# A change to a kernel

A Trainium2 kernel in raw Bass. Each change is traced through the code before it is run; then its result is given, and at the end why.

## The inputs

From the reference program:

~~~python
kernel_name = 'mk_flamingo_gated_d1_seqx_r8_20ba4e'
~~~

The reference program's inputs, by name, type and shape:

~~~text
x: float32 [1, 1024, 128]
ctx_768: float32 [1, 6404, 96]
g_xattn: float32 [1]
g_ffn: float32 [1]
L0_xattn_Wq: float32 [128, 128]
L0_xattn_bq: float32 [128]
L0_xattn_Wk: float32 [96, 128]
L0_xattn_bk: float32 [128]
L0_xattn_Wv: float32 [96, 128]
L0_xattn_bv: float32 [128]
L0_ffn_W1: float32 [8, 128, 512]
L0_ffn_b1: float32 [8, 512]
L0_ffn_W2: float32 [8, 512, 128]
L0_ffn_b2: float32 [8, 128]
L0_ffn_Wr: float32 [128, 8]
L0_ffn_br: float32 [8]
~~~

## The kernel

This version passes the check below. Parts that the changes do not touch are left out, as marked.

~~~python
from contextlib import ExitStack
import concourse.bass as bass
from concourse import mybir
F32 = mybir.dt.float32
F32R = mybir.dt.float32r
ALU = mybir.AluOpType
ACT = mybir.ActivationFunctionType
AX = mybir.AxisListType
P = 128
BANK = 512
BLOCK_TILES = [2, 3, 3]
NB = len(BLOCK_TILES)
FIRST_TILE = [sum(BLOCK_TILES[:b]) for b in range(NB)]
FFN_ORDER = [1, 0, 2]
# ... lines 15 to 20 stand in the diff
            soft1=14, soft2=15, soft3=16, turn_r=18, copy_r=19)
def attention_experts(nc, x, ctx, g_xattn, g_ffn, wq, bq, wk, bk, wv, bv, w1, b1, w2, b2, wr, br, out):
    _, NTOK, D = x.shape
    _, NKEY, C = ctx.shape
    HID = wq.shape[1]
    E, _, H = w1.shape
    NT = NTOK // P
    FULL = NKEY // P
    TAIL = NKEY - FULL * P
    NC = FULL + 1
    CA = C + 1
    NG = -(-NC // TRANSPOSE_GROUP)
    UNITS = -(-NC // 2)
    HC = H // P
    FU = E * HC
    SCALE = float(HID) ** -0.5
    MAXN = max(BLOCK_TILES) * P
    assert D == P and HID == P and sum(BLOCK_TILES) == NT and TAIL > 0 and C == 96
    xv = x.rearrange("a (p t) d -> p (a t) d", t=NT)
    outv = out.rearrange("a (p t) d -> p (a t) d", t=NT)
    ctxv = ctx[0, 0:FULL * P, :].rearrange("(p j) c -> p j c", j=FULL)
    def group_chunks(g):
# ... lines 43 to 60 stand in the diff
        def sem(name):
            return stack.enter_context(nc.semaphore(name))
        raw = sb("raw", [P, NC, C])
        ctx_hi = sb("ctx_hi", [P, NC * CA], F32R)
        ctx_lo = sb("ctx_lo", [P, NC * C], F32R)
        ctxT_hi = sb("ctxT_hi", [P, NC * P], F32R)
        ctxT_lo = sb("ctxT_lo", [P, NC * P], F32R)
        ch = ctx_hi[:, :].rearrange("p (j c) -> p j c", c=CA)
        cl = ctx_lo[:, :].rearrange("p (j c) -> p j c", c=C)
        w1_hi = ctxT_hi[:, 0:E * H]
        w1_lo = ctxT_lo[:, 0:E * H]
        w2_hi = ctx_hi[:, 0:E * H].rearrange("p (e c d) -> p e c d", e=E, d=D)
        w2_lo = ctx_lo[:, 0:E * H].rearrange("p (e c d) -> p e c d", e=E, d=D)
        w_raw = sb("w_raw", [P, W_RING, 2, H])
        ident = sb("ident", [P, P])
        wq_sb = sb("wq_sb", [P, HID])
# ... lines 77 to 85 stand in the diff
        tanh_g = sb("tanh_g", [P, 2])
        minus_half = sb("minus_half", [P, NT])
        earlier = sb("earlier", [P, E, E])
# ... lines 89 to 93 left out
        veps = sb("veps", [P, 2, NT])
        rstd = sb("rstd", [P, 2, NT])
# ... lines 96 to 98 left out
        q_hi = sb("q_hi", [CA, NTOK], F32R)
        q_lo = sb("q_lo", [C, NTOK], F32R)
        pmax = sb("pmax", [P, NT, NMAX])
        nmax = sb("nmax", [P, NT])
# ... lines 103 to 108 stand in the diff
        xT_hi = sb("xT_hi", [P, NTOK], F32R)
        xT_lo = sb("xT_lo", [P, NTOK], F32R)
        lg = sb("lg", [P, NT, E])
# ... lines 112 to 126 left out
        r_b = sb("r_b", [P, 2, MAXN])
# ... lines 128 to 131 left out
        ps = stack.enter_context(nc.psum_tensor("ps", [P, 8, BANK], F32))
        SPAIR = [ps[:, 0:2, :], ps[:, 2:4, :]]
        MPAIR = ps[:, 4:6, :]
        UB = [ps[:, 6, :], ps[:, 7, :]]
        small_in, x_in, w_consts_in = sem("small_in"), sem("x_in"), sem("w_consts_in")
        ctx_in = [sem(f"ctx_in{g}") for g in range(NG)]
# ... lines 138 to 148 stand in the diff
        u_copied, projected, resid_ready, logits_ready, soft_in, exp_ready = sem("u_copied"), sem("projected"), sem("resid_ready"), sem("logits_ready"), sem("soft_in"), sem("exp_ready")
        xT_lo_ready, routed_ready, r_turned, r_copied = sem("xT_lo_ready"), sem("routed_ready"), sem("r_turned"), sem("r_copied")
        w_hi_ready, w_lo_ready = sem("w_hi_ready"), sem("w_lo_ready")
        h_made, h_ready, h_lo_ready, h_used = sem("h_made"), sem("h_ready"), sem("h_lo_ready"), sem("h_used")
        r_spread, r_b_ready, y_scaled, y_added = sem("r_spread"), sem("r_b_ready"), sem("y_scaled"), sem("y_added")
        y_turned, result_ready = sem("y_turned"), sem("result_ready")
        dve_step = sem("dve_step")
        def width(b):
            return BLOCK_TILES[b] * P
        def tiles(b):
# ... lines 159 to 179 stand in the diff
            sync.dma_start(tok[:, :, :], xv).then_inc(x_in, 16)
            for g in range(NG):
                js = group_chunks(g)
                whole = min(js[-1] + 1, FULL)
# ... lines 184 to 189 stand in the diff
                slot, landed = w_raw[:, e % W_RING, :, :], w_in[e % W_RING]
                sync.dma_start(slot[:, 0, :], w1[e]).then_inc(landed, 16)
                sync.dma_start(slot[:, 1, :].rearrange("p (c d) -> p c d", d=D),
                               w2[e].rearrange("(c p) d -> p c d", p=P)).then_inc(landed, 16)
            for k, b in enumerate(FFN_ORDER):
                sync.wait_ge(result_ready, k + 1)
                sync.dma_start(outv[:, tiles(b), :], result[:, tiles(b), :]).then_inc(out_done, 16)
            sync.wait_ge(out_done, 16 * NB)
        @block.gpsimd
        def _(pool):
            steps = [0]
            def step(ins):
                steps[0] += 1
                ins.then_inc(pool_step, 1)
                pool.wait_ge(pool_step, steps[0])
            step(nc.gpsimd.memset(ident[:, :], 0.0))
# ... lines 206 to 220 stand in the diff
                                    base=0, pattern=[[1, E], [-1, E]], channel_multiplier=0)
            for half in range(2):
                step(nc.gpsimd.affine_select(out=sel_f, in_=sel_f, compare_op=ALU.not_equal,
# ... lines 224 to 243 stand in the diff
                b = FFN_ORDER[k]
                if e:
                    pool.wait_ge(y_scaled, k * E + e + 1)
                    if e > 1:
                        pool.wait_ge(y_added, k * (E - 1) + e - 1)
                    nc.gpsimd.tensor_tensor(acc[:, span(b)], acc[:, span(b)], y_r[:, e % 2, 0:width(b)],
                                            ALU.add).then_inc(y_added, 1)
            for e in range(E):
                pool.wait_ge(w_hi_ready, e + 1)
                nc.gpsimd.tensor_tensor(w1_lo[:, e * H:(e + 1) * H], w_raw[:, e % W_RING, 0, :],
                                        w1_hi[:, e * H:(e + 1) * H].bitcast(F32), ALU.subtract)
                nc.gpsimd.tensor_tensor(w2_lo[:, e, :, :].rearrange("p c d -> p (c d)"),
# ... lines 256 to 293 stand in the diff
                nc.scalar.copy(xT[:, span(b)], UB[0][:, 0:width(b)]).then_inc(x_copied, 1)
# ... lines 295 to 320 stand in the diff
                    act.wait_ge(ex_used, (b + 1) * UNITS)
                    nc.scalar.copy(u_sb[:, 0:n], UB[b % 2][0:CA, 0:n]).then_inc(u_copied, 1)
                if i == POST["turn"]:
                    act.wait_ge(x_turned, NB + b + 1)
                    nc.scalar.copy(xT[:, span(b)], UB[b % 2][:, 0:n])
                    nc.scalar.copy(xT_hi[:, span(b)], UB[b % 2][:, 0:n]).then_inc(x_copied, 1)
                if i == POST["soft2"]:
                    act.wait_ge(soft_in, b + 1)
                    nc.scalar.activation(le[:, tiles(b), :], ld[:, tiles(b), :], ACT.Exp).then_inc(exp_ready, 1)
                if i == POST["copy_r"]:
                    act.wait_ge(r_turned, b + 1)
                    nc.scalar.copy(rT[:, span(b)], UB[b % 2][0:2 * E, 0:n]).then_inc(r_copied, 1)
            for b in range(NB):
                n = width(b)
                for i in range(UNITS):
# ... lines 336 to 341 stand in the diff
                    scores = SPAIR[u % 2][:, 0:len(js), 0:n]
                    nc.scalar.activation(ex_pair(ex, u % P_RING, js, n), scores, ACT.Exp)
                    nc.scalar.activation(ex_pair(ex_hi, u % P_RING, js, n), scores, ACT.Exp).then_inc(ex_ready, 1)
                    if b:
                        post(b - 1, i)
            for k, b in enumerate(FFN_ORDER):
# ... lines 348 to 362 stand in the diff
                    nc.scalar.activation(hid(ex, u, n), src, ACT.Relu, bias=cols[:, i:i + 1])
                    nc.scalar.activation(hid(ex_hi, u, n), src, ACT.Relu, bias=cols[:, i:i + 1]).then_inc(h_ready, 1)
                    if k == 0:
                        post(NB - 1, i)
        @block.vector
        def _(dve):
            steps = [0]
            def step(ins):
                steps[0] += 1
                ins.then_inc(dve_step, 1)
                dve.wait_ge(dve_step, steps[0])
            def statistics(which, b):
                for t in range(BLOCK_TILES[b]):
                    last = nc.vector.bn_stats(stats[:, which, FIRST_TILE[b] + t, :], tok[:, FIRST_TILE[b] + t, :])
                step(last)
                for t in range(BLOCK_TILES[b]):
                    last = nc.vector.bn_aggr(mv[:, which, FIRST_TILE[b] + t, :], stats[:, which, FIRST_TILE[b] + t, :])
                step(last)
                nc.vector.tensor_scalar(veps[:, which, tiles(b)], mv[:, which, tiles(b), 1], EPS, None,
                                        ALU.add).then_inc(var_ready, 1)
            def normalize(which, b):
                dve.wait_ge(rstd_ready, which * NB + b + 1)
                for t in range(FIRST_TILE[b], FIRST_TILE[b] + BLOCK_TILES[b]):
# ... lines 386 to 414 stand in the diff
                                        negate=True).then_inc(nmax_ready, 1)
            def row_max(b):
# ... lines 417 to 447 stand in the diff
                nt = BLOCK_TILES[b]
                bank = UB[b % 2]
                if i == POST["residual"]:
                    dve.wait_ge(projected, b + 1)
                    proj = bank[:, 0:nt * (HID + 1)].rearrange("p (t h) -> p t h", h=HID + 1)
                    step(nc.vector.reciprocal(rsum[:, ts], proj[:, :, HID]))
                    dve.wait_ge(tanh_ready, 1)
                    step(nc.vector.tensor_scalar(gsum[:, ts], rsum[:, ts], tanh_g[:, 0:1], None, ALU.mult))
                    for t in range(nt):
                        ft = FIRST_TILE[b] + t
# ... lines 458 to 462 left out
                if i == POST["normalize"]:
                    normalize(1, b)
                if i == POST["split"]:
                    dve.wait_ge(x_copied, NB + b + 1)
                    nc.vector.tensor_tensor(xT_lo[:, span(b)], xT[:, span(b)], xT_hi[:, span(b)].bitcast(F32),
# ... lines 468 to 474 stand in the diff
                    nc.vector.tensor_tensor(ld[:, ts, :], lg[:, ts, :],
                                            lmax[:, ts].unsqueeze(2).to_broadcast([P, nt, E]),
                                            ALU.subtract).then_inc(soft_in, 1)
                    own = lg[:, ts, :].unsqueeze(3).to_broadcast([P, nt, E, E])
# ... lines 479 to 487 left out
                if i == POST["soft3"]:
# ... lines 489 to 496 left out
                    step(nc.vector.reciprocal(pinv[:, ts], psumw[:, ts]))
                    step(nc.vector.tensor_tensor(routed[:, ts, :], picked[:, ts, :],
                                                 pinv[:, ts].unsqueeze(2).to_broadcast([P, nt, E]), ALU.mult))
                    step(nc.vector.tensor_copy(r_hi[:, ts, :], routed[:, ts, :]))
# ... lines 501 to 532 stand in the diff
                dve.wait_ge(h_used, k * FU + (e + 1) * HC)
                dve.wait_ge(r_b_ready, k * E + e + 1)
                if e > 2 or (k and e > 0):
# ... lines 536 to 539 left out
                nc.vector.scalar_tensor_tensor(out=dst, in0=MPAIR[:, e % 2, 0:n],
                                               scalar=cols[:, E * HC + e:E * HC + e + 1],
                                               in1=r_b[:, e % 2, 0:n], op0=ALU.add, op1=ALU.mult).then_inc(y_scaled, 1)
            def finish_block(k):
                b = FFN_ORDER[k]
                dve.wait_ge(y_turned, k + 1)
                nt = BLOCK_TILES[b]
# ... lines 547 to 569 stand in the diff
                    if k == 0:
                        post(NB - 1, i)
            scale_output(NB - 1, E - 1)
            finish_block(NB - 1)
# ... lines 574 to 590 stand in the diff
                for t in range(BLOCK_TILES[b]):
                    last = nc.tensor.transpose(bank[:, t * P:(t + 1) * P], norm[:, FIRST_TILE[b] + t, :], ident[:, :])
# ... lines 593 to 599 stand in the diff
                pe.wait_ge(q_copied, b + 1)
# ... lines 601 to 620 stand in the diff
                    ft = FIRST_TILE[b] + t
                    last = nc.tensor.matmul(MPAIR[C:CA, 0, t * P:(t + 1) * P], nmax[:, ft:ft + 1], ident[:, :],
                                            start=True, stop=True)
                last.then_inc(max_row, 1)
            def q_chain(b):
                if b > 0:
                    pe.wait_ge(qk_copied, b)
# ... lines 628 to 653 stand in the diff
                n = width(b)
# ... lines 655 to 662 stand in the diff
                    dst = SPAIR[u % 2][:, k, 0:n]
                    keys = slice(j * P, (j + 1) * P)
                    nc.tensor.matmul(dst, ctxT_hi[0:CA, keys], q_hi[:, span(b)], start=True, stop=False)
                    nc.tensor.matmul(dst, ctxT_hi[0:C, keys], q_lo[:, span(b)], start=False, stop=False)
                    last = nc.tensor.matmul(dst, ctxT_lo[0:C, keys], q_hi[0:C, span(b)], start=False, stop=True)
                last.then_inc(scores_ready, 1)
            def values(b, i):
                u = b * UNITS + i
                n = width(b)
                js = unit_chunks(i)
                dst = UB[b % 2]
                pe.wait_ge(lo_ready, u + 1)
                if b == 0:
                    g = js[-1] // TRANSPOSE_GROUP
# ... lines 677 to 682 stand in the diff
                    nc.tensor.matmul(dst[0:CA, 0:n], ch[:, j, :], hi, start=(j == 0), stop=False)
                    nc.tensor.matmul(dst[0:C, 0:n], cl[:, j, :], hi, start=False, stop=False)
                    last = nc.tensor.matmul(dst[0:CA, 0:n], ch[:, j, :], lo, start=False, stop=(j == NC - 1))
                last.then_inc(ex_used, 1)
            def post(b, i):
                n, nt = width(b), BLOCK_TILES[b]
# ... lines 689 to 694 stand in the diff
                    last.then_inc(projected, 1)
                if i == POST["turn"]:
                    turn_x(1, b, bank)
                if i == POST["logits"]:
                    pe.wait_ge(x_copied, NB + b + 1)
                    for t in range(nt):
                        ft = FIRST_TILE[b] + t
                        last = nc.tensor.matmul(bank[:, t * E:(t + 1) * E], xT[:, ft * P:(ft + 1) * P], wr_sb[:, :],
                                                start=True, stop=True)
                    last.then_inc(logits_ready, 1)
                if i == POST["turn_r"]:
# ... lines 706 to 709 left out
                    last.then_inc(r_turned, 1)
# ... lines 711 to 722 left out
            def hidden(k, i):
# ... lines 724 to 726 left out
                if i % HC == 0:
# ... lines 728 to 733 left out
                    if k * E + e >= 1:
                        pe.wait_ge(r_b_ready, k * E + e)
                    nc.tensor.matmul(UB[1][:, 0:n], sel[:, e, :], rT[:, span(b)], start=True, stop=True).then_inc(r_spread, 1)
# ... lines 737 to 742 left out
                nc.tensor.matmul(dst, w1_lo[:, rows_], xT_hi[:, span(b)], start=False, stop=True).then_inc(h_made, 1)
            def expert_out(k, i):
                b, u = FFN_ORDER[k], k * FU + i
                n = width(b)
                e, c = divmod(i, HC)
                pe.wait_ge(h_lo_ready, u + 1)
                if c == 0 and k * E + e >= 2:
                    pe.wait_ge(y_scaled, k * E + e - 1)
                dst = MPAIR[:, e % 2, 0:n]
                hi, lo = hid(ex_hi, u, n), hid(ex_lo, u, n)
                nc.tensor.matmul(dst, w2_hi[:, e, c, :], hi, start=(c == 0), stop=False)
                nc.tensor.matmul(dst, w2_hi[:, e, c, :], lo, start=False, stop=False)
                nc.tensor.matmul(dst, w2_lo[:, e, c, :], hi, start=False, stop=(c == HC - 1)).then_inc(h_used, 1)
            def turn_output(k):
# ... lines 757 to 760 left out
                    pe.wait_ge(result_ready, k)
                for t in range(BLOCK_TILES[b]):
# ... lines 763 to 769 stand in the diff
                    if k == 0:
# ... lines 771 to 778 stand in the diff
        'L0_ffn_br']
_OUTS = [((1, 1024, 128), 'float32')]
# ... lines 781 to 798 left out
~~~

## The check

Each version is built for the chip and then run in the instruction-level simulator with its race detector on. The run must end, and the outputs must be finite and agree with the reference within bounds. A version can fail by a data race, a semaphore race, a deadlock, NaN or inf, wrong values, a read of memory that it has not written, or a refusal by the build. The simulator fills memory that was never written with NaN and refuses most reads of bytes that still belong to an earlier tile.

## Change 1, to the kernel above

~~~diff
--- before.py
+++ after.py
@@ -15,6 +15,8 @@
 TRANSPOSE_GROUP = 8
 LAG = 2
 P_RING = 3
+H_LAG = 3
+H_RING = 2 * P_RING
 W_RING = 2
 EPS = 1e-5
 POST = dict(u_copy=3, project=5, residual=6, normalize=8, turn=10, split=11, logits=13,
@@ -43,18 +45,19 @@
         return range(g * TRANSPOSE_GROUP, min((g + 1) * TRANSPOSE_GROUP, NC))
     def unit_chunks(i):
         return range(2 * i, min(2 * i + 2, NC))
-    def max_slots(b):
-        n, wide = BLOCK_TILES[b], NKEY // (2 * BANK)
-        last = NKEY - wide * 2 * BANK
-        assert last <= BANK
-        slots = [((t,), 2 * BANK * w, BANK, w) for w in range(wide) for t in range(n)]
-        slots += [(tuple(range(t, min(t + 2, n))), 2 * BANK * wide, last, wide) for t in range(0, n, 2)]
-        return slots
-    NMAX = NKEY // (2 * BANK) + 1
-    SLOTS = [max_slots(b) for b in range(NB)]
+    NMAX = -(-NKEY // BANK)
+    SLOTS = [[(t, w * BANK, min(BANK, NKEY - w * BANK), w) for w in range(NMAX) for t in range(n)]
+             for n in BLOCK_TILES]
     SLOTS_BEFORE = [sum(len(s) for s in SLOTS[:b]) for b in range(NB)]
-    FIRST_SLOT_UNIT = 1
     MAX_ROW_UNIT = UNITS - 2
+    def slots_at(b, i):
+        if b + 1 == NB or i >= MAX_ROW_UNIT - 2:
+            return []
+        n = len(SLOTS[b + 1])
+        return range(i * n // (MAX_ROW_UNIT - 2), (i + 1) * n // (MAX_ROW_UNIT - 2))
+    def split_unit(e):
+        last_chunk = ((e + 1) * H - 1) // C
+        return last_chunk // 2
     with ExitStack() as stack:
         def sb(name, shape, dt=F32):
             return stack.enter_context(nc.sbuf_tensor(name, shape, dt))
@@ -77,9 +80,10 @@
         wk_sb = sb("wk_sb", [CA, HID])
         wkT = sb("wkT", [HID, CA])
         wv_sb = sb("wv_sb", [CA, HID + 1])
-        NROW = E * HC + E + 1
+        NROW = E * HC + E
         rows = sb("rows", [NROW, P])
         cols = sb("cols", [P, NROW])
+        bq_sb = sb("bq_sb", [P, 1])
         wr_sb = sb("wr_sb", [P, E])
         br_sb = sb("br_sb", [P, E])
         gates = sb("gates", [P, 2])
@@ -103,6 +107,7 @@
         ex = sb("ex", [P, P_RING, 2 * MAXN])
         ex_hi = sb("ex_hi", [P, P_RING, 2 * MAXN], F32R)
         ex_lo = sb("ex_lo", [P, P_RING, 2 * MAXN], F32R)
+        ctxT_f = ex[:, :, :].rearrange("p r n -> p (r n)")
         u_sb = sb("u_sb", [CA, MAXN])
         rsum = sb("rsum", [P, NT])
         gsum = sb("gsum", [P, NT])
@@ -138,11 +143,13 @@
         w_in = [sem(f"w_in{r}") for r in range(W_RING)]
         out_done = sem("out_done")
         ident_ready, pad_zeroed, ones_ready, sel_ready, pool_step = sem("ident_ready"), sem("pad_zeroed"), sem("ones_ready"), sem("sel_ready"), sem("pool_step")
+        column_ready = sem("column_ready")
         small_turned, small_copied, tanh_ready = sem("small_turned"), sem("small_copied"), sem("tanh_ready")
+        rows_turned, rows_copied, psum_ones = sem("rows_turned"), sem("rows_copied"), sem("psum_ones")
         var_ready, rstd_ready, norm_ready = sem("var_ready"), sem("rstd_ready"), sem("norm_ready")
         x_turned, x_copied = sem("x_turned"), sem("x_copied")
         q_made, q_copied, qk_made, qk_copied, q_lo_ready = sem("q_made"), sem("q_copied"), sem("qk_made"), sem("qk_copied"), sem("q_lo_ready")
-        ctx_turned, ctxT_hi_ready, ctxT_lo_ready = sem("ctx_turned"), sem("ctxT_hi_ready"), sem("ctxT_lo_ready")
+        ctx_turned, ctxT_hi_ready, ctxT_f_ready, ctxT_lo_ready = sem("ctx_turned"), sem("ctxT_hi_ready"), sem("ctxT_f_ready"), sem("ctxT_lo_ready")
         ctx_hi_ready, ctx_lo_ready = sem("ctx_hi_ready"), sem("ctx_lo_ready")
         max_scores, max_reduced, nmax_ready, max_row, row_ready = sem("max_scores"), sem("max_reduced"), sem("nmax_ready"), sem("max_row"), sem("row_ready")
         scores_ready, ex_ready, lo_ready, ex_used = sem("scores_ready"), sem("ex_ready"), sem("lo_ready"), sem("ex_used")
@@ -159,21 +166,15 @@
             return slice(FIRST_TILE[b], FIRST_TILE[b] + BLOCK_TILES[b])
         def span(b):
             return slice(FIRST_TILE[b] * P, (FIRST_TILE[b] + BLOCK_TILES[b]) * P)
-        def max_pair(b, s):
-            return SPAIR[1] if b == 0 and s % 2 else MPAIR
-        def slots_at(b, i):
-            if b + 1 == NB:
-                return []
-            s = i - FIRST_SLOT_UNIT
-            return [s] if 0 <= s < len(SLOTS[b + 1]) else []
-        assert all(len(SLOTS[b + 1]) + FIRST_SLOT_UNIT < MAX_ROW_UNIT for b in range(NB - 1))
+        def flat(pair):
+            return pair.rearrange("p k n -> p (k n)")
         assert POST["copy_r"] < UNITS
         def bank_of_hidden(u):
             return ps[:, u % 4, :]
         def ex_pair(buf, slot, chunks, n):
             return buf[:, slot, 0:len(chunks) * n].rearrange("p (k n) -> p k n", n=n)
         def hid(buf, u, n):
-            return buf[:, u % P_RING, 0:n]
+            return buf[:, :, :].rearrange("p r n -> p (r n)")[:, (u % H_RING) * MAXN:(u % H_RING) * MAXN + n]
         block = stack.enter_context(nc.Block())
         @block.sync
         def _(sync):
@@ -184,6 +185,14 @@
                 sync.dma_start(raw[:, js[0]:whole, :], ctxv[:, js[0]:whole, :]).then_inc(ctx_in[g], 16)
             sync.wait_ge(pad_zeroed, 1)
             sync.dma_start(raw[0:TAIL, FULL, :], ctx[0, FULL * P:NKEY, :]).then_inc(ctx_in[NG - 1], 16)
+            sync.dma_start(wv_sb[0:C, 0:HID], wv).then_inc(w_consts_in, 16)
+            sync.dma_start(wv_sb[C:CA, 0:HID], bv.rearrange("(a h) -> a h", a=1)).then_inc(w_consts_in, 16)
+            sync.dma_start(wr_sb[:, :], wr).then_inc(w_consts_in, 16)
+            sync.dma_start(br_sb[:, :], br.rearrange("(a e) -> a e", a=1).partition_broadcast(P)).then_inc(w_consts_in, 16)
+            sync.dma_start(gates[:, 0:1], g_xattn.rearrange("(a e) -> a e", a=1).partition_broadcast(P)).then_inc(w_consts_in, 16)
+            sync.dma_start(gates[:, 1:2], g_ffn.rearrange("(a e) -> a e", a=1).partition_broadcast(P)).then_inc(w_consts_in, 16)
+            sync.dma_start(rows[0:E * HC, :], b1.rearrange("e (c p) -> (e c) p", p=P)).then_inc(w_consts_in, 16)
+            sync.dma_start(rows[E * HC:NROW, :], b2).then_inc(w_consts_in, 16)
             for e in range(E):
                 if e >= W_RING:
                     sync.wait_ge(w_lo_ready, e - W_RING + 1)
@@ -206,15 +215,41 @@
             nc.gpsimd.affine_select(out=ident[:, :], in_=ident[:, :], compare_op=ALU.not_equal, fill=1.0,
                                     base=0, pattern=[[-1, P]], channel_multiplier=1).then_inc(ident_ready, 1)
             nc.gpsimd.memset(raw[:, FULL, :], 0.0).then_inc(pad_zeroed, 1)
-            nc.gpsimd.memset(minus_half[:, :], -0.5)
-            step(nc.gpsimd.memset(wv_sb[:, HID:HID + 1], 0.0))
-            step(nc.gpsimd.memset(wv_sb[C:CA, HID:HID + 1], 1.0))
-            step(nc.gpsimd.memset(ctxT_hi[C:CA, 0:NKEY].bitcast(F32), 1.0))
+            step(nc.gpsimd.memset(minus_half[:, :], -0.5))
+            def inverse_deviation(k):
+                which, b = k // NB, k % NB
+                pool.wait_ge(var_ready, k + 1)
+                nc.gpsimd.tensor_tensor(rstd[:, which, tiles(b)], veps[:, which, tiles(b)],
+                                        minus_half[:, tiles(b)], ALU.pow).then_inc(rstd_ready, 1)
+            inverse_deviation(0)
+            last = (NG - 1) * TRANSPOSE_GROUP * P
+            pool.wait_ge(rstd_ready, 1)
+            step(nc.gpsimd.memset(ctxT_hi[C:CA, last:NKEY].bitcast(F32), 1.0))
             step(nc.gpsimd.memset(ctxT_hi[C:CA, NKEY:NC * P].bitcast(F32), 0.0))
             nc.gpsimd.memset(ch[:, 0:FULL, C].bitcast(F32), 1.0)
             step(nc.gpsimd.memset(ch[:, FULL, C:CA].bitcast(F32), 0.0))
             nc.gpsimd.memset(ch[0:TAIL, FULL, C:CA].bitcast(F32), 1.0).then_inc(ones_ready, 1)
             pool.wait_ge(ones_ready, 1)
+            for g in range(NG):
+                js = group_chunks(g)
+                w = len(js) * P
+                pool.wait_ge(ctxT_f_ready, g + 1)
+                nc.gpsimd.tensor_tensor(ctxT_lo[0:C, js[0] * P:js[0] * P + w],
+                                        ctxT_f[0:C, g % 2 * TRANSPOSE_GROUP * P:g % 2 * TRANSPOSE_GROUP * P + w],
+                                        ctxT_hi[0:C, js[0] * P:js[0] * P + w].bitcast(F32),
+                                        ALU.subtract).then_inc(ctxT_lo_ready, 1)
+                if g + 1 < NB:
+                    inverse_deviation(g + 1)
+            for g in range(NG):
+                js = group_chunks(g)
+                pool.wait_ge(ctx_hi_ready, g + 1)
+                nc.gpsimd.tensor_tensor(cl[:, js[0]:js[-1] + 1, :], raw[:, js[0]:js[-1] + 1, :],
+                                        ch[:, js[0]:js[-1] + 1, 0:C].bitcast(F32),
+                                        ALU.subtract).then_inc(ctx_lo_ready, 1)
+            pool.wait_ge(ctx_lo_ready, NG)
+            step(nc.gpsimd.memset(wv_sb[:, HID:HID + 1], 0.0))
+            nc.gpsimd.memset(wv_sb[C:CA, HID:HID + 1], 1.0).then_inc(column_ready, 1)
+            pool.wait_ge(column_ready, 1)
             nc.gpsimd.memset(earlier[:, :, :], 1.0)
             step(nc.gpsimd.memset(sel_f, 0.0))
             nc.gpsimd.affine_select(out=earlier[:, :, :], in_=earlier[:, :, :], compare_op=ALU.is_gt, fill=0.0,
@@ -224,20 +259,6 @@
                                              fill=1.0, base=-E * half, pattern=[[-1, E], [0, P]],
                                              channel_multiplier=1))
             nc.gpsimd.tensor_copy(sel[:, :, :], sel_f).then_inc(sel_ready, 1)
-            def inverse_deviation(k):
-                which, b = k // NB, k % NB
-                pool.wait_ge(var_ready, k + 1)
-                nc.gpsimd.tensor_tensor(rstd[:, which, tiles(b)], veps[:, which, tiles(b)],
-                                        minus_half[:, tiles(b)], ALU.pow).then_inc(rstd_ready, 1)
-            inverse_deviation(0)
-            for g in range(NG):
-                js = group_chunks(g)
-                pool.wait_ge(ctx_hi_ready, g + 1)
-                nc.gpsimd.tensor_tensor(cl[:, js[0]:js[-1] + 1, :], raw[:, js[0]:js[-1] + 1, :],
-                                        ch[:, js[0]:js[-1] + 1, 0:C].bitcast(F32),
-                                        ALU.subtract).then_inc(ctx_lo_ready, 1)
-                if g + 1 < NB:
-                    inverse_deviation(g + 1)
             for b in range(NB - 1):
                 inverse_deviation(NB + b)
             def add_output(k, e):
@@ -256,38 +277,35 @@
                                         w_raw[:, e % W_RING, 1, :],
                                         w2_hi[:, e, :, :].rearrange("p c d -> p (c d)").bitcast(F32),
                                         ALU.subtract).then_inc(w_lo_ready, 1)
-                if e == 1:
-                    inverse_deviation(2 * NB - 1)
-                if e >= 2:
-                    add_output(0, e - 2)
-            for e in range(E - 2, E):
-                add_output(0, e)
-            for k in range(1, NB):
+            inverse_deviation(2 * NB - 1)
+            for k in range(NB):
                 for e in range(E):
                     add_output(k, e)
         @block.scalar
         def _(act):
-            act.dma_start(rows[0:E * HC, :], b1.rearrange("e (c p) -> (e c) p", p=P)).then_inc(small_in, 16)
-            act.dma_start(rows[E * HC:E * HC + E, :], b2).then_inc(small_in, 16)
-            act.dma_start(rows[E * HC + E:NROW, :], bq.rearrange("(a h) -> a h", a=1)).then_inc(small_in, 16)
             act.dma_start(wk_sb[0:C, :], wk).then_inc(small_in, 16)
             act.dma_start(wk_sb[C:CA, :], bk.rearrange("(a h) -> a h", a=1)).then_inc(small_in, 16)
-            act.dma_start(wq_sb[:, :], wq).then_inc(w_consts_in, 16)
-            act.dma_start(wv_sb[0:C, 0:HID], wv).then_inc(w_consts_in, 16)
-            act.dma_start(wv_sb[C:CA, 0:HID], bv.rearrange("(a h) -> a h", a=1)).then_inc(w_consts_in, 16)
-            act.dma_start(wr_sb[:, :], wr).then_inc(w_consts_in, 16)
-            act.dma_start(br_sb[:, :], br.rearrange("(a e) -> a e", a=1).partition_broadcast(P)).then_inc(w_consts_in, 16)
-            act.dma_start(gates[:, 0:1], g_xattn.rearrange("(a e) -> a e", a=1).partition_broadcast(P)).then_inc(w_consts_in, 16)
-            act.dma_start(gates[:, 1:2], g_ffn.rearrange("(a e) -> a e", a=1).partition_broadcast(P)).then_inc(w_consts_in, 16)
+            act.dma_start(wq_sb[:, :], wq).then_inc(small_in, 16)
+            act.dma_start(bq_sb[:, :], bq.rearrange("(h a) -> h a", a=1)).then_inc(small_in, 16)
+            act.preload_act_table(ACT.Exp)
             act.wait_ge(small_turned, 1)
-            nc.scalar.copy(cols[:, :], UB[1][:, 0:NROW])
-            nc.scalar.copy(wkT[:, :], UB[1][:, 64:64 + CA]).then_inc(small_copied, 1)
+            nc.scalar.copy(wkT[:, :], UB[1][:, 0:CA]).then_inc(small_copied, 1)
+            def copy_ctxT(g):
+                js = group_chunks(g)
+                w = len(js) * P
+                rows_ = CA if g + 1 < NG else C
+                act.wait_ge(ctx_turned, g + 1)
+                if g == 0:
+                    act.wait_ge(psum_ones, 1)
+                nc.scalar.copy(ctxT_hi[0:rows_, js[0] * P:js[0] * P + w],
+                               flat(SPAIR[g % 2])[0:rows_, 0:w]).then_inc(ctxT_hi_ready, 1)
+                if g >= 2:
+                    act.wait_ge(ctxT_lo_ready, g - 1)
+                half = g % 2 * TRANSPOSE_GROUP * P
+                nc.scalar.copy(ctxT_f[0:C, half:half + w], flat(SPAIR[g % 2])[0:C, 0:w]).then_inc(ctxT_f_ready, 1)
             def copy_ctx(g):
                 js = group_chunks(g)
-                w = len(js) * P
-                act.wait_ge(ctx_turned, g + 1)
-                nc.scalar.copy(ctxT_hi[0:C, js[0] * P:js[0] * P + w],
-                               SPAIR[0].rearrange("p k n -> p (k n)")[0:C, 0:w]).then_inc(ctxT_hi_ready, 1)
+                act.wait_ge(ctx_in[g], 16 if js[-1] < FULL else 32)
                 nc.scalar.copy(ch[:, js[0]:js[-1] + 1, 0:C], raw[:, js[0]:js[-1] + 1, :]).then_inc(ctx_hi_ready, 1)
             def copy_x(b):
                 act.wait_ge(x_turned, b + 1)
@@ -295,26 +313,30 @@
             def copy_q(b):
                 act.wait_ge(q_made, b + 1)
                 nc.scalar.activation(qT[:, 0:width(b)], UB[1][:, 0:width(b)], ACT.Identity,
-                                     bias=cols[:, NROW - 1:NROW]).then_inc(q_copied, 1)
+                                     bias=bq_sb[:, :]).then_inc(q_copied, 1)
             def copy_qk(b):
                 act.wait_ge(qk_made, b + 1)
                 nc.scalar.activation(q_f[:, span(b)], UB[0][0:CA, 0:width(b)], ACT.Copy, scale=SCALE)
                 nc.scalar.activation(q_hi[:, span(b)], UB[0][0:CA, 0:width(b)], ACT.Copy,
                                      scale=SCALE).then_inc(qk_copied, 1)
-            copy_ctx(0)
+            copy_ctxT(0)
             copy_x(0)
             copy_q(0)
-            copy_ctx(1)
             copy_qk(0)
-            act.wait_ge(w_consts_in, 7 * 16)
-            nc.scalar.activation(tanh_g[:, :], gates[:, :], ACT.Tanh).then_inc(tanh_ready, 1)
+            copy_ctxT(1)
             for g in range(2, NG):
-                copy_ctx(g)
-                b = g - 3
+                copy_ctxT(g)
+                b = g - 2
                 if 1 <= b < NB:
                     copy_x(b)
                     copy_q(b)
                     copy_qk(b)
+            for g in range(NG):
+                copy_ctx(g)
+            act.wait_ge(w_consts_in, 8 * 16)
+            nc.scalar.activation(tanh_g[:, :], gates[:, :], ACT.Tanh).then_inc(tanh_ready, 1)
+            act.wait_ge(rows_turned, 1)
+            nc.scalar.copy(cols[:, :], UB[1][:, 0:NROW]).then_inc(rows_copied, 1)
             def post(b, i):
                 n = width(b)
                 if i == POST["u_copy"]:
@@ -336,6 +358,8 @@
                     u = b * UNITS + i
                     js = unit_chunks(i)
                     act.wait_ge(scores_ready, u + 1)
+                    if u == 0:
+                        act.wait_ge(ctxT_lo_ready, NG)
                     if u >= P_RING:
                         act.wait_ge(ex_used, u - P_RING + 1)
                         act.wait_ge(lo_ready, u - P_RING + 1)
@@ -348,15 +372,10 @@
                 n = width(b)
                 for i in range(FU):
                     u = k * FU + i
-                    if i % HC == 0:
-                        act.wait_ge(r_spread, k * E + i // HC + 1)
-                        if k * E + i // HC >= 2:
-                            act.wait_ge(y_scaled, k * E + i // HC - 1)
-                        nc.scalar.copy(r_b[:, (i // HC) % 2, 0:n], UB[1][:, 0:n]).then_inc(r_b_ready, 1)
                     act.wait_ge(h_made, u + 1)
-                    if u >= P_RING:
-                        act.wait_ge(h_used, u - P_RING + 1)
-                        act.wait_ge(h_lo_ready, u - P_RING + 1)
+                    if u >= H_RING:
+                        act.wait_ge(h_used, u - H_RING + 1)
+                        act.wait_ge(h_lo_ready, u - H_RING + 1)
                     else:
                         act.wait_ge(ex_used, NB * UNITS)
                     src = bank_of_hidden(u)[:, 0:n]
@@ -386,29 +405,15 @@
                     last = nc.vector.tensor_scalar(norm[:, t, :], tok[:, t, :], mv[:, which, t, 0:1],
                                                    rstd[:, which, t:t + 1], ALU.subtract, ALU.mult)
                 last.then_inc(norm_ready, 1)
-            def split_ctxT(g):
-                js = group_chunks(g)
-                w = len(js) * P
-                dve.wait_ge(ctxT_hi_ready, g + 1)
-                nc.vector.tensor_tensor(ctxT_lo[0:C, js[0] * P:js[0] * P + w],
-                                        SPAIR[0].rearrange("p k n -> p (k n)")[0:C, 0:w],
-                                        ctxT_hi[0:C, js[0] * P:js[0] * P + w].bitcast(F32),
-                                        ALU.subtract).then_inc(ctxT_lo_ready, 1)
             def split_q(b):
                 dve.wait_ge(qk_copied, b + 1)
                 nc.vector.tensor_tensor(q_lo[:, span(b)], q_f[0:C, span(b)], q_hi[0:C, span(b)].bitcast(F32),
                                         ALU.subtract).then_inc(q_lo_ready, 1)
             def reduce_max(b, s):
-                ts, _, w, place = SLOTS[b][s]
+                t, _, w, place = SLOTS[b][s]
                 dve.wait_ge(max_scores, SLOTS_BEFORE[b] + s + 1)
-                t0 = FIRST_TILE[b] + ts[0]
-                pair = max_pair(b, s)
-                if place < NMAX - 1:
-                    ins = nc.vector.tensor_reduce(pmax[:, t0, place:place + 1], pair[:, :, 0:w], AX.XY, ALU.max)
-                else:
-                    ins = nc.vector.tensor_reduce(pmax[:, t0:t0 + len(ts), place], pair[:, 0:len(ts), 0:w],
-                                                  AX.X, ALU.max)
-                ins.then_inc(max_reduced, 1)
+                nc.vector.tensor_reduce(pmax[:, FIRST_TILE[b] + t, place:place + 1], MPAIR[:, s % 2, 0:w], AX.X,
+                                        ALU.max).then_inc(max_reduced, 1)
             def finish_max(b):
                 dve.wait_ge(max_reduced, SLOTS_BEFORE[b] + len(SLOTS[b]))
                 nc.vector.tensor_reduce(nmax[:, tiles(b)], pmax[:, tiles(b), :], AX.X, ALU.max,
@@ -417,31 +422,21 @@
                 dve.wait_ge(max_row, b + 1)
                 nc.vector.tensor_tensor(q_hi[C:CA, span(b)], MPAIR[C:CA, 0, 0:width(b)], q_f[C:CA, span(b)],
                                         ALU.add).then_inc(row_ready, 1)
+            nc.vector.memset(flat(SPAIR[0])[C:CA, :], 1.0)
+            nc.vector.memset(flat(SPAIR[1])[C:CA, :], 1.0).then_inc(psum_ones, 1)
             dve.wait_ge(x_in, 16)
             statistics(0, 0)
-            split_ctxT(0)
             normalize(0, 0)
-            split_ctxT(1)
+            for b in range(1, NB):
+                statistics(0, b)
+                normalize(0, b)
             split_q(0)
-            first = SLOTS[0]
-            nb0 = BLOCK_TILES[0]
-            for g in range(1, NG):
-                if g > 1:
-                    split_ctxT(g)
-                if g < NB:
-                    statistics(0, g)
-                for s in range((g - 1) * nb0, g * nb0):
-                    reduce_max(0, s)
-                if g < NB:
-                    normalize(0, g)
-                b = g - 3
-                if 1 <= b < NB:
-                    split_q(b)
-            for s in range((NG - 1) * nb0, len(first)):
+            for s in range(len(SLOTS[0])):
                 reduce_max(0, s)
+                if s == 5 * BLOCK_TILES[0]:
+                    for b in range(1, NB):
+                        split_q(b)
             finish_max(0)
-            for b in range(max(1, NG - 3), NB):
-                split_q(b)
             row_max(0)
             def post(b, i):
                 n, ts = width(b), tiles(b)
@@ -468,7 +463,7 @@
                                             ALU.subtract).then_inc(xT_lo_ready, 1)
                 if i == POST["soft1"]:
                     dve.wait_ge(logits_ready, b + 1)
-                    dve.wait_ge(w_consts_in, 7 * 16)
+                    dve.wait_ge(w_consts_in, 8 * 16)
                     step(nc.vector.tensor_tensor(lg[:, ts, :], bank[:, 0:nt * E].rearrange("p (t e) -> p t e", e=E),
                                                  br_sb[:, :].unsqueeze(1).to_broadcast([P, nt, E]), ALU.add))
                     step(nc.vector.tensor_reduce(lmax[:, ts], lg[:, ts, :], AX.X, ALU.max))
@@ -501,32 +496,38 @@
                     nc.vector.tensor_copy(r_cat[:, ts, 0:E], r_hi[:, ts, :].bitcast(F32))
                     nc.vector.tensor_tensor(r_cat[:, ts, E:2 * E], routed[:, ts, :], r_hi[:, ts, :].bitcast(F32),
                                             ALU.subtract).then_inc(routed_ready, 1)
+            def round_weights(e):
+                dve.wait_ge(ex_used, (NB - 1) * UNITS + split_unit(e) + 1)
+                dve.wait_ge(w_in[e % W_RING], 32 * (e // W_RING + 1))
+                nc.vector.tensor_copy(w1_hi[:, e * H:(e + 1) * H], w_raw[:, e % W_RING, 0, :])
+                nc.vector.tensor_copy(w2_hi[:, e, :, :].rearrange("p c d -> p (c d)"),
+                                      w_raw[:, e % W_RING, 1, :]).then_inc(w_hi_ready, 1)
             for b in range(NB):
                 n = width(b)
                 for i in range(UNITS):
                     u = b * UNITS + i
                     js = unit_chunks(i)
+                    for s in slots_at(b, i):
+                        reduce_max(b + 1, s)
                     dve.wait_ge(ex_ready, u + 1)
                     if u >= P_RING:
                         dve.wait_ge(ex_used, u - P_RING + 1)
                     m = len(js) * n
                     nc.vector.tensor_tensor(ex_lo[:, u % P_RING, 0:m], ex[:, u % P_RING, 0:m],
                                             ex_hi[:, u % P_RING, 0:m].bitcast(F32), ALU.subtract).then_inc(lo_ready, 1)
-                    for s in slots_at(b, i):
-                        reduce_max(b + 1, s)
+                    for e in range(E):
+                        if b == NB - 1 and i == min(split_unit(e) + LAG + 2, UNITS - 1):
+                            round_weights(e)
                     if b + 1 < NB and i == MAX_ROW_UNIT - 1:
                         finish_max(b + 1)
                     if b + 1 < NB and i == MAX_ROW_UNIT:
                         row_max(b + 1)
                     if b:
                         post(b - 1, i)
-            def round_weights(e):
-                if e == 0:
-                    dve.wait_ge(ex_used, NB * UNITS)
-                dve.wait_ge(w_in[e % W_RING], 32 * (e // W_RING + 1))
-                nc.vector.tensor_copy(w1_hi[:, e * H:(e + 1) * H], w_raw[:, e % W_RING, 0, :])
-                nc.vector.tensor_copy(w2_hi[:, e, :, :].rearrange("p c d -> p (c d)"),
-                                      w_raw[:, e % W_RING, 1, :]).then_inc(w_hi_ready, 1)
+            def spread_row(k, e):
+                dve.wait_ge(r_spread, k * E + e + 1)
+                nc.vector.tensor_copy(r_b[:, e % 2, 0:width(FFN_ORDER[k])],
+                                      UB[1][:, 0:width(FFN_ORDER[k])]).then_inc(r_b_ready, 1)
             def scale_output(k, e):
                 b = FFN_ORDER[k]
                 n = width(b)
@@ -547,23 +548,21 @@
                 src = UB[0][:, 0:nt * P].rearrange("p (t d) -> p t d", d=P)
                 nc.vector.scalar_tensor_tensor(out=result[:, tiles(b), :], in0=src, scalar=tanh_g[:, 1:2],
                                                in1=tok[:, tiles(b), :], op0=ALU.mult, op1=ALU.add).then_inc(result_ready, 1)
-            round_weights(0)
-            round_weights(1)
             for k, b in enumerate(FFN_ORDER):
                 n = width(b)
                 for i in range(FU):
                     u = k * FU + i
                     e = i // HC
-                    if k == 0 and i % HC == 0 and 2 <= e + 1 < E:
-                        round_weights(e + 1)
+                    if i % HC == 0:
+                        spread_row(k, e)
                     dve.wait_ge(h_ready, u + 1)
-                    if u >= P_RING:
-                        dve.wait_ge(h_used, u - P_RING + 1)
+                    if u >= H_RING:
+                        dve.wait_ge(h_used, u - H_RING + 1)
                     nc.vector.tensor_tensor(hid(ex_lo, u, n), hid(ex, u, n), hid(ex_hi, u, n).bitcast(F32),
                                             ALU.subtract).then_inc(h_lo_ready, 1)
-                    if i % HC == LAG and e > 0:
+                    if i % HC == H_LAG and e > 0:
                         scale_output(k, e - 1)
-                    if i == LAG and k > 0:
+                    if i == H_LAG and k > 0:
                         scale_output(k - 1, E - 1)
                     if i == 2 * HC and k > 0:
                         finish_block(k - 1)
@@ -574,17 +573,15 @@
         @block.tensor
         def _(pe):
             pe.wait_ge(ident_ready, 1)
-            pe.wait_ge(small_in, 5 * 16)
-            nc.tensor.transpose(UB[1][:, 0:NROW], rows[:, :], ident[0:NROW, 0:NROW])
-            nc.tensor.transpose(UB[1][:, 64:64 + CA], wk_sb[:, :], ident[0:CA, 0:CA]).then_inc(small_turned, 1)
+            pe.wait_ge(small_in, 4 * 16)
+            nc.tensor.transpose(UB[1][:, 0:CA], wk_sb[:, :], ident[0:CA, 0:CA]).then_inc(small_turned, 1)
             def turn_ctx(g):
                 js = group_chunks(g)
                 pe.wait_ge(ctx_in[g], 16 if js[-1] < FULL else 32)
-                if g:
-                    pe.wait_ge(ctxT_lo_ready, g)
-                flat = SPAIR[0].rearrange("p k n -> p (k n)")
+                if g >= 2:
+                    pe.wait_ge(ctxT_f_ready, g - 1)
                 for k, j in enumerate(js):
-                    last = nc.tensor.transpose(flat[0:C, k * P:(k + 1) * P], raw[:, j, :], ident[:, :])
+                    last = nc.tensor.transpose(flat(SPAIR[g % 2])[0:C, k * P:(k + 1) * P], raw[:, j, :], ident[:, :])
                 last.then_inc(ctx_turned, 1)
             def turn_x(which, b, bank):
                 pe.wait_ge(norm_ready, which * NB + b + 1)
@@ -593,7 +590,6 @@
                 last.then_inc(x_turned, 1)
             def make_q(b):
                 pe.wait_ge(small_copied, 1)
-                pe.wait_ge(w_consts_in, 7 * 16)
                 pe.wait_ge(x_copied, b + 1)
                 nc.tensor.matmul(UB[1][:, 0:width(b)], wq_sb[:, :], xT[:, span(b)], start=True, stop=True).then_inc(q_made, 1)
             def make_qk(b):
@@ -601,20 +597,14 @@
                 nc.tensor.matmul(UB[0][0:CA, 0:width(b)], wkT[:, :], qT[:, 0:width(b)], start=True,
                                  stop=True).then_inc(qk_made, 1)
             def score_for_max(b, s):
-                ts, key0, w, place = SLOTS[b][s]
-                pair = max_pair(b, s)
-                if b == 0:
-                    if s >= 2:
-                        pe.wait_ge(max_reduced, s - 1)
-                else:
+                t, key, w, place = SLOTS[b][s]
+                ft = FIRST_TILE[b] + t
+                if s >= 2:
+                    pe.wait_ge(max_reduced, SLOTS_BEFORE[b] + s - 1)
+                elif b:
                     pe.wait_ge(row_ready, b)
-                    pe.wait_ge(max_reduced, SLOTS_BEFORE[b] + s)
-                for k in range(2 if place < NMAX - 1 else len(ts)):
-                    t = FIRST_TILE[b] + (ts[0] if place < NMAX - 1 else ts[k])
-                    key = key0 + (k * BANK if place < NMAX - 1 else 0)
-                    last = nc.tensor.matmul(pair[:, k, 0:w], q_hi[:, t * P:(t + 1) * P], ctxT_hi[0:CA, key:key + w],
-                                            start=True, stop=True)
-                last.then_inc(max_scores, 1)
+                nc.tensor.matmul(MPAIR[:, s % 2, 0:w], q_hi[:, ft * P:(ft + 1) * P], ctxT_hi[0:CA, key:key + w],
+                                 start=True, stop=True).then_inc(max_scores, 1)
             def turn_max(b):
                 pe.wait_ge(nmax_ready, b + 1)
                 for t in range(BLOCK_TILES[b]):
@@ -628,26 +618,25 @@
                 turn_x(0, b, UB[0])
                 make_q(b)
                 make_qk(b)
-            nb0 = BLOCK_TILES[0]
             turn_ctx(0)
-            turn_x(0, 0, UB[0])
-            make_q(0)
             turn_ctx(1)
-            make_qk(0)
+            q_chain(0)
             pe.wait_ge(qk_copied, 1)
-            for g in range(1, NG):
+            per_group = TRANSPOSE_GROUP * P // BANK * BLOCK_TILES[0]
+            for g in range(NG):
                 if g > 1:
                     turn_ctx(g)
-                if g == 1:
-                    pe.wait_ge(ones_ready, 1)
-                for s in range((g - 1) * nb0, g * nb0):
-                    score_for_max(0, s)
-                b = g - 3
+                b = g - 2
                 if 1 <= b < NB:
                     q_chain(b)
-            pe.wait_ge(ctxT_hi_ready, NG)
-            for s in range((NG - 1) * nb0, len(SLOTS[0])):
-                score_for_max(0, s)
+                pe.wait_ge(ctxT_hi_ready, g + 1)
+                if g == NG - 1:
+                    pe.wait_ge(ones_ready, 1)
+                for s in range(g * per_group, min((g + 1) * per_group, len(SLOTS[0]))):
+                    score_for_max(0, s)
+            pe.wait_ge(w_consts_in, 8 * 16)
+            pe.wait_ge(qk_copied, NB)
+            nc.tensor.transpose(UB[1][:, 0:NROW], rows[:, :], ident[0:NROW, 0:NROW]).then_inc(rows_turned, 1)
             turn_max(0)
             def scores(b, i):
                 u = b * UNITS + i
@@ -655,8 +644,10 @@
                 if i == 0:
                     pe.wait_ge(row_ready, b + 1)
                     pe.wait_ge(q_lo_ready, b + 1)
-                if u == 0:
-                    pe.wait_ge(ctxT_lo_ready, NG)
+                if b == 0:
+                    pe.wait_ge(ctxT_lo_ready, unit_chunks(i)[-1] // TRANSPOSE_GROUP + 1)
+                if u < 2:
+                    pe.wait_ge(ctxT_f_ready, NG)
                 if u >= 2:
                     pe.wait_ge(ex_ready, u - 1)
                 for k, j in enumerate(unit_chunks(i)):
@@ -677,6 +668,8 @@
                     pe.wait_ge(ctx_lo_ready, g + 1)
                 if i == 0 and b >= 2:
                     pe.wait_ge(r_copied, b - 1)
+                if i == 0 and b == 1:
+                    pe.wait_ge(rows_copied, 1)
                 for k, j in enumerate(js):
                     hi = ex_hi[:, u % P_RING, k * n:(k + 1) * n]
                     lo = ex_lo[:, u % P_RING, k * n:(k + 1) * n]
@@ -689,6 +682,7 @@
                 bank = UB[b % 2]
                 if i == POST["project"]:
                     pe.wait_ge(u_copied, b + 1)
+                    pe.wait_ge(column_ready, 1)
                     for t in range(nt):
                         last = nc.tensor.matmul(bank[:, t * (HID + 1):(t + 1) * (HID + 1)], u_sb[:, t * P:(t + 1) * P],
                                                 wv_sb[:, :], start=True, stop=True)
@@ -763,7 +757,7 @@
                     ft = FIRST_TILE[b] + t
                     last = nc.tensor.transpose(UB[0][:, t * P:(t + 1) * P], acc[:, ft * P:(ft + 1) * P], ident[:, :])
                 last.then_inc(y_turned, 1)
-            for v in range(NB * FU + LAG):
+            for v in range(NB * FU + H_LAG):
                 k, i = divmod(v, FU)
                 if k < NB:
                     hidden(k, i)
@@ -771,8 +765,8 @@
                         post(NB - 1, i)
                     if k > 0 and i == 2 * HC - 1:
                         turn_output(k - 1)
-                if v >= LAG:
-                    expert_out(*divmod(v - LAG, FU))
+                if v >= H_LAG:
+                    expert_out(*divmod(v - H_LAG, FU))
             turn_output(NB - 1)
 _INS = ['x', 'ctx_768', 'g_xattn', 'g_ffn', 'L0_xattn_Wq', 'L0_xattn_bq', 'L0_xattn_Wk', 'L0_xattn_bk',
         'L0_xattn_Wv', 'L0_xattn_bv', 'L0_ffn_W1', 'L0_ffn_b1', 'L0_ffn_W2', 'L0_ffn_b2', 'L0_ffn_Wr',
~~~

### Trace

1. The hunks in order.
   - Constants: H_LAG=3, H_RING=6.
   - SLOTS become one bank each; NMAX, slots_at and split_unit change.
   - NROW shrinks; bq_sb is new; ctxT_f is a view of ex.
   - New semaphores: column_ready, rows_turned, rows_copied, psum_ones, ctxT_f_ready.
   - hid uses a ring of six 384-wide slots.
   - Sync takes eight w_consts_in DMAs.
   - Pool takes the ctxT_lo subtraction, and the wv column is set later.
   - ACT loads four small_in DMAs, copies ctxT_hi and ctxT_f, and copies ctx and cols later.
   - DVE sets the PSUM ones, reduces one bank per slot, calls split_q inside the slot loop, rounds weights inside the last attention block, and copies r_b.
   - PE alternates SPAIR for turn_ctx, places q_chain at g-2, scores MPAIR[s % 2] per group, and turns rows later.

2. Sizes. `assert POST["copy_r"] < UNITS` gives UNITS >= 20, so NC >= 39 and NG >= 5. NKEY exceeds 38*128=4864, so NMAX >= 10 and len(SLOTS[0]) >= 20. ctxT_f is 3*768=2304 wide and its two halves need 2048. The six hid slots fill 6*384=2304 exactly. Both fit.

3. Semaphore totals. small_in receives wk, bk, wq and bq, four DMAs, and PE waits for 4*16. w_consts_in receives wv, bv, wr, br, two gates, b1 and b2, eight DMAs, and every wait asks for 8*16. Both waits are for the full total. bq_sb is read by ACT only after q_made, which follows PE's small_in wait.

4. PSUM ones. DVE writes partition 96 of SPAIR[0] and SPAIR[1] as F32, a legal 4-byte write. PE transposes write partitions 0 to 95, other quadrants. ACT's 97-row copy waits psum_ones at g=0. The last group copies only C rows, and pool sets row 96 from `last` on, with PE waiting ones_ready at g == NG-1. Every byte has a writer.

5. Start-up order. Pool runs inverse_deviation(0) after var_ready 1, which DVE gives from statistics(0,0). Then for g=0 it waits ctxT_f_ready 1, subtracts, and runs inverse_deviation(1); for g=1 it waits ctxT_f_ready 2 and runs inverse_deviation(2). DVE's normalize(0,1) and normalize(0,2) need those. ACT's copy_ctxT(1) follows copy_qk(0), whose inputs need only norm_ready 1, and PE issues both turn_ctx(0) and turn_ctx(1) before q_chain(0). DVE therefore reaches `split_q(0)` (qk_copied 1) and its slot loop.

6. Block-0 slots on PE. `per_group = TRANSPOSE_GROUP * P // BANK * BLOCK_TILES[0]` is 1024 // 512 * 2 = 4. So g=0 scores s=0..3, g=1 s=4..7, g=2 s=8..11, g=3 s=12..15 and g=4 s=16..19. `b = g - 2` with `1 <= b < NB` runs q_chain(1) at g=3 before s=12, and q_chain(2) at g=4 before s=16. Each slot runs `if s >= 2: pe.wait_ge(max_reduced, SLOTS_BEFORE[b] + s - 1)`, so s=2 needs 1, s=12 needs 11 and s=13 needs 12.

7. Block-0 slots on DVE. reduce_max(0, s) waits max_scores s+1 and adds one to max_reduced. `if s == 5 * BLOCK_TILES[0]` fires at s=10, after reduce_max(0, 10), when max_reduced stands at 11. Then `for b in range(1, NB): split_q(b)` waits qk_copied 2 and then qk_copied 3. Can PE supply both from there?

8. The value 2: PE finishes s=11 (needs 10), enters g=3, runs turn_ctx(3) and q_chain(1). ACT at g=3 does copy_ctxT(3), then copy_x(1), copy_q(1), copy_qk(1), raising qk_copied to 2. split_q(1) goes through. PE then runs s=12, which needs 11 and passes.

9. The value 3: only copy_qk(2) gives it, and it waits qk_made 3 from make_qk(2) inside q_chain(2) at g=4. PE must first complete s=13, 14 and 15 in its stream. s=13 waits max_reduced 12. That increment is reduce_max(0, 11) on DVE, which stands behind split_q(2), waiting qk_copied 3. ACT meanwhile stands in copy_ctxT(4), waiting for ctx_turned 5, which PE also gives only at g=4. The cycle is PE at max_reduced >= 12, DVE at qk_copied >= 3, ACT at PE.

10. Is there another increment of max_reduced or a looser count? Block 0 has SLOTS_BEFORE 0, and reduce_max is the only printed increment. Tail slots do not matter, since s=13 exists with at least 20 slots. The engine streams are in order for these waits, so no timing avoids the cycle.

11. Remaining places. round_weights waits ex_used for split_unit(e), computed with the narrowest chunk width 96, which also covers widths 97 and 128. The r_b copy on DVE waits r_spread, and PE waits r_b_ready before reusing UB[1]. UB[1] for rows waits qk_copied NB, and values(1, 0) waits rows_copied. Some waits of hidden are left out; these places come after the stuck point anyway.

12. Weighing: no earlier race or illegal operand emerged in the printed prologue. The stop among score_for_max(0, 13), split_q(2) and q_chain(2) is certain on every schedule and comes before any output. The forecast is a deadlock.

Verdict before the run: it deadlocks (chance of passing: 3 in 100).

### Result

The version deadlocked.

~~~text
DeadlockException: Deadlock detected!
simulate(): machine quiescent with 47 timeline(s) still parked — deadlock:
  core 0 I-1290: parked on SemWait { wait: SyncWait { sync_type: semaphore, id: 133, ant_name: Some("qk_copied"), wait_mode: sem_ge_imm, wait_value: Some(3), wait_reg: None }, receive_overhead_ns: 7 }
  core 0 I-134: parked on SemWait { wait: SyncWait { sync_type: semaphore, id: 137, ant_name: Some("ctxT_f_ready"), wait_mode: sem_ge_imm, wait_value: Some(5), wait_reg: None }, receive_overhead_ns: 35 }
[cut]
~~~

## Trying a fix

Steps 8 and 9 found this fault. I-1290, parked on `qk_copied` at 3, is the wait of `split_q(2)`; I-134, on `ctxT_f_ready` at 5, is the Pool's for group 4. The repair must move the splits past `q_chain(2)`, which precedes slot 16.

~~~diff
--- before.py
+++ after.py
@@ -434,5 +434,5 @@
             for s in range(len(SLOTS[0])):
                 reduce_max(0, s)
-                if s == 5 * BLOCK_TILES[0]:
+                if s == 8 * BLOCK_TILES[0]:
                     for b in range(1, NB):
                         split_q(b)
~~~

The splits now follow `reduce_max(0, 16)`. Its `max_scores` count of 17 comes from slot 16, which PE issues after `q_chain(2)`, so `qk_copied` reaches 3 without another reduction. Slot 16 exists, as there are at least 20, and `q_lo_ready` is first needed by `scores` after all of them. The remaining risk is a second fault in the attention or expert blocks that the stop hid, where some waits are left out. Chance of passing: 85 in 100.

The patched version failed with a data race.

~~~text
RaceCondition: Single-core race (core 0)
WRITE(r_b) without proper synchronization with prior op READ(r_b) which is DVE instruction #323, but this WRITE is only synchronized with DVE instructions through #320.
Prior Instruction I-1909 : DVE TensorScalarPtr wait:S[r_b_ready]>=1 out=[dt.float32@acc_set+256:[[1024, 128], [1, 384]]] in=[dt.float32@ps_set+2048:[[4096, 128], [1, 384]], dt.float32@cols_set+32:[[40, 128], [1, 1]], dt.float32@r_b_set:[[768, 128], [1, 384]]] op0=AluOpType.add reverse0=False op1=AluOpType.mult reverse1=False apply_transpose=False is_tensor_scalar_addr=False is_scalar_tensor_tensor=True is_tensor_tensor_scan=False negate_second_output=False  update:S[y_scaled]++1
Current Instruction I-1911 : DVE TensorCopy wait:S[r_spread]>=3 out=[dt.float32@r_b_set:[[768, 128], [1, 384]]] in=[dt.float32@ps_set+3584:[[4096, 128], [1, 384]]]  update:S[r_b_ready]++1
~~~

### A second try, on top of the first

The deadlock is gone, and a data race that it hid now shows. I-1909 is `scale_output(0, 0)`, which reads `r_b[:, 0, :]` and adds one to `y_scaled`; I-1911 is `spread_row(0, 2)`, waiting `r_spread` at 3, which overwrites that half because `e % 2` repeats. Both stand on DVE, but program order alone is not accepted: the write is synchronized only through DVE instruction #320, while the read is #323. The change moved this copy from ACT to `spread_row` and dropped the wait on `y_scaled` for `k * E + i // HC - 1`. The repair needs that count in the copy's new place: `k * E + e - 1` once `k * E + e` is at least 2. One wait in `spread_row` covers every expert and block, so no other call needs one.

~~~diff
--- before.py
+++ after.py
@@ -527,4 +527,6 @@
             def spread_row(k, e):
                 dve.wait_ge(r_spread, k * E + e + 1)
+                if k * E + e >= 2:
+                    dve.wait_ge(y_scaled, k * E + e - 1)
                 nc.vector.tensor_copy(r_b[:, e % 2, 0:width(FFN_ORDER[k])],
                                       UB[1][:, 0:width(FFN_ORDER[k])]).then_inc(r_b_ready, 1)
~~~

The wait counts `scale_output` of the expert two before, the last reader of the same half. DVE issues that call earlier, at `H_LAG` in the preceding expert; `cols` is 40 wide, and with 8 experts `HC` is 4, so index 3 exists and also serves the block boundaries. No deadlock follows. The remaining risk is another same-engine hazard later in the expert blocks, in the six-slot `hid` ring or in the left-out lines. Chance of passing: 84 in 100.

The patched version passed the check.

The patched version passed, so both waits are met in this run; it was not run on a chip. The patch cures the cycle and restores the dropped order, keeping the splits in the slot loop. The first cause says "must move the splits past `q_chain(2)`": only `split_q(2)` had to move, and `s=13` is late enough, because slot 15 needs `max_reduced` 14. The second hunk had no run on the unpatched splits.

## Why change 1 failed

The deciding rule comes from the code: a wait may not stand ahead of the increment that its own producer needs. Before the change, `split_q` for the later blocks stood at `b = g - 3` behind that group's reductions, or after `finish_max(0)`. A chip would hang too, since the Trainium skill's page "Debugging Trainium Hangs" names an unsatisfiable set of semaphore waits as a cause of hangs.

The second rule is the check's: a compute engine's copy may overwrite a buffer half that an earlier compute instruction reads only after a wait or an explicit drain that covers that reader, on the same engine too. ACT's removed wait had supplied it. No chip run is shown.

The trace in hindsight. The forecast was right. Steps 7 to 9 decided it, and they hold. The Pool's parked wait agrees with step 9's ACT stop before group 4.

Step 11 left a gap: it names r_spread and r_b_ready for the r_b copy, but not the y_scaled wait removed with the ACT block. PE's own y_scaled wait in `expert_out`, before the matmul that raises r_spread for that copy, reaches only k*E+e-2, one short of k*E+e-1. The first run stopped too early to show this; the run after the first try reported the race, and the patched version adds the wait. Step 11 also rests partly on left-out lines of `hidden`, and its remark that these places come after the stuck point kept the gap out of the forecast without closing it.

To carry over. When a consumer is moved into a loop that feeds back to its producer's engine, compute the iteration at which the producer is issued on its queue and check that the loop's credits reach it before the consumer's wait. Do this for the last block, not only the first. When a copy moves to another engine, carry over each wait that guarded its destination, unless another wait in the new place already gives that order.
